# A change to a kernel

A Trainium2 kernel in Tile. Each change is traced through the code before it is run; then its result is given, and at the end why.

## The inputs

From the reference program:

~~~python
kernel_name = 'mk_gnn_preln_d1_gnn_r8_884bc8'
~~~

The reference program's inputs, by name, type and shape:

~~~text
x: float32 [12500, 128]
src: int32 [400000]
dst: int32 [400000]
edge_attr_32: float32 [400000, 32]
edge_weight1: float32 [400000, 1]
node_vec1: float32 [12500, 1]
L0_gnn_w_src: float32 [128, 128]
L0_gnn_b_src: float32 [128]
L0_gnn_w_dst: float32 [128, 128]
L0_gnn_fc_w1: float32 [32, 64]
L0_gnn_fc_b1: float32 [64]
L0_gnn_fc_w2: float32 [64, 64]
L0_gnn_fc_b2: float32 [64]
L0_gnn_fc_w3: float32 [64, 128]
L0_gnn_fc_b3: float32 [128]
L0_gnn_w_sep: float32 [128, 256]
L0_gnn_b_sep: float32 [256]
L0_gnn_alpha_dot: float32 [1, 8, 16]
L0_gnn_w_proj: float32 [128, 128]
L0_gnn_b_proj: float32 [128]
~~~

## The kernel

This version passes the check below. Parts that the changes do not touch are left out, as marked.

~~~python
from contextlib import ExitStack
import numpy as np
import concourse.bass as bass
import concourse.tile as tile
from concourse import mybir
from concourse.bass import ds
from concourse.masks import make_identity
from concourse._compat import with_exitstack
F32 = mybir.dt.float32
BF16 = mybir.dt.bfloat16
I32 = mybir.dt.int32
AF = mybir.ActivationFunctionType
ALU = mybir.AluOpType
AX = mybir.AxisListType
PSUM = bass.MemoryType.PSUM
DRAM = bass.MemoryType.DRAM
P = 128
C = 128
H = 8
RAD = 32
BANK = 512
FC = 64
ROW = C + H
RESTART = -(2.0**126)
SKIP = 2.0**20
LN_EPS = 1e-5
RP = 125
TPI = 125
SORT_T = 25
CH = 4
GRP = 16
T = 128
TS = 4
SEC = T * TS
W = 64
# ... lines 36 to 42 stand in the diff
    x, src, dst = a["x"], a["src"], a["dst"]
    ea, ew = a["edge_attr_32"], a["edge_weight1"]
    N, E = x.shape[0], src.shape[0]
    NB = -(-N // P)
    NT = E // P
    RC = E // RP
    NS = -(-E // SEC)
    NP = NS // 2
    NX = -(-NP // MP) * MP * PR
    assert NT * P == E and RC * RP == E and NT % TPI == 0 and NT % SORT_T == 0
    assert NB <= P and N < SKIP and E % T == 0 and NS % 34 == 0 and NP % 2 == 1
    dram = ctx.enter_context(tc.tile_pool(name="dram", bufs=1, space=DRAM))
    const = ctx.enter_context(tc.tile_pool(name="const", bufs=1))
    t_src = dram.tile([N, C], F32, name="t_src")
    t_dst = dram.tile([N + W, C], F32, name="t_dst")
    agg = dram.tile([N + W, ROW], F32, name="agg")
    xb = dram.tile([N, C], F32, name="xb")
    win = dram.tile([NS * W, ROW], F32, name="win")
    obs_d = dram.tile([2 * NS, ROW], F32, name="obs_d")
    ends_d = dram.tile([1, 2 * NS + 2], I32, name="ends_d")
    max_d = dram.tile([H, 2 * NS], F32, name="max_d")
    sc_d = [dram.tile([MP // 2, P, SEC], F32, name=f"sc_d{i}") for i in range(2)]
    dstp = dram.tile([E + 2, 1], I32, name="dstp")
    same = dram.tile([1, NX + 1], BF16, name="same")
    src_s = dram.tile([E, 1], I32, name="src_s")
    ew_s = dram.tile([E, 1], F32, name="ew_s")
    ea_s = dram.tile([E, RAD], F32, name="ea_s")
    NF = N // P
    tail = N - NF * P
    assert NB == NF + 1
    XG = 14
    groups = [(t, min(t + XG, NF)) for t in range(0, NF, XG)]
    x_v = x[0:NF * P, :].rearrange("(p t) c -> p t c", t=NF)
    xb_v = xb[0:NF * P, :].rearrange("(p t) c -> p t c", t=NF)
    quads = [(t, min(t + 4, NB)) for t in range(0, NB, 4)]
    Q = len(quads)
    def rows(t):
        return P if t < NF else tail
    def blocks(t0, t1):
        return [(P, t0, min(t1, NF))] * (t0 < NF) + [(tail, NF, NB)] * (t1 > NF)
    ident = const.tile([P, P], F32, name="ident")
    make_identity(nc, ident)
    eps = const.tile([P, 1], F32, name="eps")
    nc.vector.memset(eps, LN_EPS)
    ones = const.tile([P, P], F32, name="ones")
    nc.vector.memset(ones, 1.0)
    carry = const.tile([P, 3, 1], F32, name="carry")
    nc.vector.memset(carry, 0.0)
    bad = const.tile([1, 1], I32, name="bad")
    lane = const.tile([P, P], F32, name="lane")
    nc.gpsimd.iota(lane, pattern=[[1, P]], base=0, channel_multiplier=0,
                   allow_small_or_imprecise_dtypes=True)
    part = const.tile([P, 1], F32, name="part")
    nc.gpsimd.iota(part, pattern=[[0, 1]], base=0, channel_multiplier=1,
                   allow_small_or_imprecise_dtypes=True)
    part8 = const.tile([P, 1], F32, name="part8")
    nc.vector.tensor_scalar(part8, part, float(H), None, op0=ALU.mult)
    spread = const.tile([MQ, P], BF16, name="spread")
    below = const.tile([MQ, P], F32, name="below")
    nc.vector.tensor_scalar(below, lane[:MQ, :], part8[:MQ], None, op0=ALU.subtract)
    above = const.tile([MQ, P], F32, name="above")
    nc.vector.tensor_scalar(above, below, 0.0, None, op0=ALU.is_ge)
    nc.vector.scalar_tensor_tensor(spread, below, float(H), above, op0=ALU.is_lt, op1=ALU.mult)
    zc = 5
    assert N % RP == 0 and N // RP % zc == 0
    z = const.tile([RP, zc * ROW], F32, name="z")
    nc.gpsimd.memset(z, 0.0)
    base = const.tile([1, 2, NP], I32, name="base")
    def zero(i):
        av = agg[0:N, :].rearrange("(p t) c -> p (t c)", p=RP)
        nc.sync.dma_start(out=av[:, i * zc * ROW:(i + 1) * zc * ROW], in_=z)
        if i == 0:
            nc.sync.dma_start(out=agg[N:N + W, :], in_=z[:W, 0:ROW])
    NZ = N // RP // zc
    def mark():
        with tc.tile_pool(name="mark", bufs=1) as mp:
            cur = mp.tile([RP, RC], I32, name="cur")
            prev = mp.tile([RP, RC], I32, name="prev")
            nc.sync.dma_start(out=cur, in_=dstp[1:E + 1, :].rearrange("(p c) o -> p (c o)", p=RP))
            nc.sync.dma_start(out=prev, in_=dstp[0:E, :].rearrange("(p c) o -> p (c o)", p=RP))
# ... lines 123 to 126 left out
    with tc.tile_pool(name="node", bufs=2) as np_, tc.tile_pool(name="node1", bufs=1) as n1, \
# ... lines 128 to 191 left out
        assert NB % 2 == 0
# ... lines 193 to 216 left out
        def turn(i):
            t0, t1 = quads[i]
            h = hs.pop(i)
# ... lines 220 to 284 left out
        NE = 2 * NS
        NC = -(-NE // P)
        ids = const.tile([P, NC], I32, name="ids")
        def places():
            to = n1.tile([NC, 2, P], I32, name="to")
            nc.vector.memset(to, -1)
            for j in range(2):
                nc.sync.dma_start(out=to[0:NC - 1, j, :], in_=ends_d[:, 1 + j:1 + j + (NC - 1) * P]
                                  .rearrange("o (g p) -> (o g) p", p=P))
                nc.sync.dma_start(out=to[NC - 1:NC, j, 0:NE - (NC - 1) * P],
                                  in_=ends_d[:, 1 + j + (NC - 1) * P:1 + j + NE])
            on = n1.tile([NC, P], F32, name="on")
            nc.vector.tensor_tensor(on, to[:, 0, :], to[:, 1, :], op=ALU.is_equal)
            nc.vector.scalar_tensor_tensor(on, on, SKIP, to[:, 0, :], op0=ALU.mult, op1=ALU.add)
            pt = nps.tile([P, NC], F32, name="pb", bufs=1)
            nc.tensor.transpose(pt, on, ident[:NC, :NC])
# ... lines 301 to 304 left out
        tgt = const.tile([P, NP], F32, name="tgt")
# ... lines 306 to 381 left out
    def edges(src_r, ew_r, ea_t, key):
# ... lines 383 to 385 left out
        with tc.tile_pool(name=f"idx_{key}", bufs=1) as ip, \
                tc.tile_pool(name=f"ld_{key}", bufs=3) as lp, \
                tc.tile_pool(name=f"gt_{key}", bufs=6) as gp, \
                tc.tile_pool(name=f"sb_{key}", bufs=2) as sp, \
# ... lines 390 to 431 left out
            def front(c):
# ... lines 433 to 435 left out
                gs, gd = gathered.pop(c)
# ... lines 437 to 476 left out
            def scores(c):
                t0, n = chunks[c]
                w = n * P
                mT, al = fronts.pop(c)
# ... lines 481 to 485 left out
                if c:
                    last, lw = states[c - 1][0], chunks[c - 1][1] * P
                    nc.vector.tensor_copy(X[:, 0, 0:1], last[:, 0, lw:lw + 1])
# ... lines 489 to 498 left out
                nc.scalar.activation(ex[:, :, :w], ex[:, :, :w], AF.Exp)
                states[c] = (X, ex, mT)
            def sums(c):
# ... lines 502 to 508 left out
                if c:
                    last, lw = states[c - 1][0], chunks[c - 1][1] * P
                    ini = [last[:, k, lw:lw + 1] for k in (1, 2)]
# ... lines 512 to 539 left out
            NC = len(chunks)
            for g in range(2):
                loads(g)
            for c in range(min(4, NC)):
                gather(c)
            for c0 in range(0, NC + 4, 2):
                for c in (c0, c0 + 1):
                    if c < NC:
                        g, o = divmod(chunks[c][0], GRP)
                        if o == 0 and (g + 2) * GRP < TPI:
                            loads(g + 2)
                    if 4 <= c + 4 < NC:
                        gather(c + 4)
                for c in (c0, c0 + 1):
                    if c < NC:
                        front(c)
                for c in (c0 - 2, c0 - 1):
                    if 0 <= c < NC:
                        scores(c)
                for c in (c0 - 2, c0 - 1):
                    if 0 <= c < NC:
                        sums(c)
                for c in (c0 - 4, c0 - 3):
                    if 0 <= c < NC:
# ... lines 564 to 580 left out
            above = k1.tile([P, P], F32, name="above")
# ... lines 582 to 642 left out
                    at = k2.tile([P, NB], F32, name="at")
# ... lines 644 to 664 left out
    def windows():
# ... lines 666 to 669 left out
        assert tiles(NP - 1, 0) == TS and 0 < tiles(NP - 1, 1) < TS
        with tc.tile_pool(name="ps", bufs=1, space=PSUM) as pp, \
                tc.manual_schedule(), ExitStack() as held, ExitStack() as work:
            lp = held.enter_context(tc.tile_pool(name="ld", bufs=2, side="right"))
            sp = work.enter_context(tc.tile_pool(name="wk2", bufs=2))
# ... lines 675 to 677 left out
            eTs, h1s, h2s, ohT, m3, mr, mTs, als, S_all, sms, Ps, Pem, pvx, ohs, accs, xs, Ms, pms, p3s, rads, rel, locs, made = (
# ... lines 679 to 704 left out
            def prep_turn(u):
                rows = made.pop(u)
# ... lines 707 to 711 left out
            def loc_turn(u):
                o = BANK // 2 + u % 2 * P
                locs[u] = bank[:T, o:o + P]
                nc.tensor.transpose(locs[u], rel.pop(u), ident)
# ... lines 716 to 748 left out
            def split_md(k, i):
# ... lines 750 to 752 left out
                elif i == 1:
                    mr[k] = lp.tile([P, C], F32, name="mr")
                    nc.vector.tensor_sub(mr[k], md.pop(k), m3[k][:, 0, :])
                elif i == 2:
                    nc.scalar.copy(m3[k][:, 1, :], mr[k])
                else:
                    nc.vector.tensor_sub(m3[k][:, 2, :], mr.pop(k), m3[k][:, 1, :])
# ... lines 760 to 769 left out
            def e_T(k):
                ev = e_g.pop(k)
# ... lines 772 to 786 left out
            def mlp2(k):
                p2 = pp.tile([P, 2, BANK], F32, name="p3")
                h1 = h1s.pop(k)
# ... lines 790 to 808 left out
            def radial(k):
                p3 = p3s.pop(k)
                rads[k] = rad = sp.tile([C, PR], F32, name="rad", bufs=1)
                for f in range(2):
                    n = tiles(k, f) * T
                    s = slice(f * SEC, f * SEC + n)
                    nc.vector.scalar_tensor_tensor(rad[:, s], p3[:, f, 0:n], b3, w_g[k][:, s],
                                                   op0=ALU.add, op1=ALU.mult)
            def sources(k, f):
                pms[k, f] = pp.tile([C, SEC], F32, name=f"pm{f}")
                gs = gath.pop((k, f))
                for t in range(tiles(k, f)):
                    nc.tensor.matmul(pms[k, f][:, t * T:(t + 1) * T], gs[:, t, :], ident,
                                     start=(t == 0), stop=False, is_transpose=True, skip_group_check=True)
            def message(k):
                for j in range(3):
                    for f in range(2):
                        s, n = slice(f * W, (f + 1) * W), tiles(k, f) * T
                        nc.tensor.matmul(pms[k, f][:, 0:n], m3[k][s, j, :], ohT[k][s, 0:n],
                                         start=False, stop=(j == 2), skip_group_check=True)
                rad = rads.pop(k)
                mTs[k] = sp.tile([C, PR], F32, name="mT", bufs=LAG + 1)
                for f in range(2):
                    n = tiles(k, f) * T
                    s = slice(f * SEC, f * SEC + n)
                    nc.vector.scalar_tensor_tensor(mTs[k][:, s], pms.pop((k, f))[:, 0:n], b_n, rad[:, s],
                                                   op0=ALU.add, op1=ALU.mult)
            def alphas(k, f):
                pa = pp.tile([C, SEC], F32, name="pa")
                n = tiles(k, f) * T
                nc.tensor.matmul(pa[:, 0:n], w_a, mTs[k][:, f * SEC:f * SEC + n], start=True, stop=True)
                sl = sp.tile([C, SEC], F32, name="sl")
                nc.scalar.activation(sl[:, 0:n], pa[:, 0:n], AF.Silu, bias=b_a, scale=1.0)
                return pa[:, 0:n], sl[:, 0:n]
            def alphas_sum(k, f, pa, sl):
                al = sp.tile([C, SEC], F32, name="al", bufs=6)[:, 0:tiles(k, f) * T]
                nc.vector.scalar_tensor_tensor(al, pa, 0.25, sl, op0=ALU.mult, op1=ALU.add)
                als[2 * k + f] = al
            def scores(k):
                ps = pp.tile([P, SEC], F32, name="m1")
                js = range(4 if has(k) else 2)
                ns = [tiles(k - 1 + j // 2, j % 2) * T for j in js]
                for j in js:
                    nc.tensor.matmul(ps[32 * j:32 * j + 32, 0:ns[j]], w_s, als.pop(2 * k - 2 + j),
                                     start=True, stop=True)
                Sp = sp.tile([P, SEC], F32, name="Sp")
                m, b = k // MP, k % MP // 2
                if m == LAST_M:
                    if b == 0:
                        S_all[m] = sp.tile([P, SEC], F32, name="S")
                        nc.vector.memset(S_all[m], 0.0)
                    for j0 in range(0, len(ns), 2):
                        for n0, n1, j1 in ((0, ns[j0 + 1], j0 + 2), (ns[j0 + 1], ns[j0], j0 + 1)):
                            if n0 < n1:
                                q = slice(32 * j0, 32 * j1)
                                nc.scalar.activation(Sp[q, n0:n1], ps[q, n0:n1], AF.Identity, bias=b_s[q], scale=1.0)
                    for j in js:
                        q = 32 * b + H * j
                        nc.sync.dma_start(out=S_all[m][q:q + H, 0:ns[j]], in_=Sp[32 * j:32 * j + H, 0:ns[j]])
                    return
                nc.scalar.activation(Sp, ps, AF.Identity, bias=b_s, scale=1.0)
                nc.sync.dma_start(out=sc_d[m % 2][b], in_=Sp)
                if b == MP // 2 - 1:
                    S_all[m] = sp.tile([P, SEC], F32, name="S")
                    at = sc_d[m % 2][0]
                    at = bass.AP(at.tensor, at.offset, [[32 * SEC, MQ], [SEC, H], [1, SEC]])
                    nc.sync.dma_start(out=S_all[m], in_=at)
            def load_sm(m):
                sms[m] = sp.tile([MQ, SEC + 1], BF16, name="sm")
                at = same[0:1, m * MQ * SEC:m * MQ * SEC + 1]
                nc.sync.dma_start(out=sms[m], in_=bass.AP(at.tensor, at.offset, [[SEC, MQ], [1, SEC + 1]]))
            def spread_marks(m, o):
                pt = pp.tile([P, SEC], F32, name="m1")
                nc.tensor.matmul(pt, spread, sms[m][:, o:o + SEC], start=True, stop=True)
                return pt
            def softmax_up(m):
                Ms[m] = sp.tile([P, 2, SEC], F32, name="M")
                nc.vector.tensor_tensor_scan(Ms[m][:, 0, :], spread_marks(m, 0), S_all[m], RESTART,
                                             op0=ALU.add, op1=ALU.max)
            def softmax_down(m):
                M = Ms[m]
# ... lines 890 to 899 stand in the diff
                    for e, q0, q1, o in ((0, 0, n, 0), (1, 0, whole, SEC - 1),
                                         (1, whole, n, E - 1 - (NS - 1) * SEC)):
                        if q1 > q0:
                            at = max_d[0:1, (m * MQ + q0) * 2 + e:(m * MQ + q0) * 2 + e + 1]
                            at = bass.AP(at.tensor, at.offset, [[2, q1 - q0], [2 * NS, H], [1, 1]])
                            nc.sync.dma_start(out=at, in_=M[q0 * H:q1 * H, 1, o:o + 1])
            def softmax_T(m, i):
                pt = half[:T, :].rearrange("p (t q) -> p t q", t=TS // 2)
                t0 = i * (TS // 2)
                for t in range(TS // 2):
                    nc.tensor.transpose(pt[:, t, :], Ps[m][:, (t0 + t) * T:(t0 + t + 1) * T], ident)
                if i == 0:
                    Pem[m] = sp.tile([T, TS, MQ, H], F32, name="Pem")
                nc.scalar.copy(Pem[m][:, t0:t0 + TS // 2].rearrange("p t q h -> p t (q h)"), pt)
            def weights(c):
                pvx[c] = sp.tile([T, 2, TS, ROW], F32, name="pvx", bufs=3)
                q = c % MP * 2
                for f in range(2):
                    nc.scalar.copy(pvx[c][:, f, :, C:ROW], Pem[c // MP][:, :, q + f, :])
            def one_hot(c):
                loc = locs[c // 16]
                ohs[c] = sp.tile([T, 8, W], F32, name="oh", bufs=2)
                t0 = c % 16 * 8
                nc.vector.tensor_tensor(
                    ohs[c][:, :, 0:W - 1], lane[:T, 0:W - 1].unsqueeze(1).to_broadcast([T, 8, W - 1]),
                    loc[:, t0:t0 + 8].unsqueeze(2).to_broadcast([T, 8, W - 1]), op=ALU.is_equal)
                nc.vector.tensor_tensor(
                    ohs[c][:, :, W - 1].rearrange("p (f t) -> p f t", f=2),
                    loc[:, t0:t0 + 8].rearrange("p (f t) -> p f t", f=2),
                    far[:T, 2 * c:2 * c + 2].unsqueeze(2).to_broadcast([T, 2, TS]), op=ALU.is_equal)
            def values(c, f):
                V = pp.tile([T, TS, C], F32, name="V") if c < NP - LAG else \
                    pp.tile([T, TS, C], F32, name=f"pm{f}")
                n = tiles(c, f)
                for t in range(n):
                    o = f * SEC + t * T
                    nc.tensor.matmul(V[:, t, :], mTs[c][:, o:o + T], w_v, start=True, stop=True)
                q = c % MP * 2 + f
                nc.vector.tensor_mul(
                    pvx[c][:, f, 0:n, 0:C].rearrange("p t (h k) -> p t h k", h=H),
                    V[:, 0:n, :].rearrange("p t (h k) -> p t h k", h=H),
                    Pem[c // MP][:, 0:n, q, :].unsqueeze(3).to_broadcast([T, n, H, C // H]))
            def sums(c):
                acc = half[:, 0:ROW]
                for t in range(TS):
                    for f in range(2):
                        n = tiles(c, f)
                        if t < n:
                            nc.tensor.matmul(acc[f * W:(f + 1) * W, :], ohs[c][:, f * TS + t, :],
                                             pvx[c][:, f, t, :], start=(t == 0), stop=(t == n - 1),
                                             skip_group_check=True)
                ob = sp.tile([P, ROW], F32, name="ob", bufs=3)
                nc.vector.tensor_add(ob, acc, bare)
                accs[c] = ob
            def store_win(c):
                nc.sync.dma_start(out=win[c * P:(c + 1) * P, :], in_=accs[c])
            def store(c, f):
                at = nc.sync.value_load(base[0:1, f, c:c + 1])
                st = nc.sync.dma_start(out=agg[ds(at, W - 1), :], in_=accs[c][f * W:(f + 1) * W - 1, :])
                if 2 * c + 1 >= (NC - 1) * (P // 2):
                    tc.declare_no_dep(st.ins, group="combined", reason="its rows follow those of the blocks")
            def load_x(i):
                xs[i] = lp.tile([P, 4, C], F32, name="xs", bufs=1)
                for n, t0, t1 in blocks(*quads[i]):
                    o = quads[i][0]
                    nc.sync.dma_start(out=xs[i][:n, t0 - o:t1 - o, :],
                                      in_=x_v[:, t0:t1, :] if n == P else x[NF * P:N, :].unsqueeze(1))
            def add_x(i):
                t = xs.pop(i)
                for n, t0, t1 in blocks(*quads[i]):
                    u = t[:n, t0 - quads[i][0]:t1 - quads[i][0], :]
                    for j in range(t1 - t0):
                        nc.vector.tensor_add(u[:, j, :], u[:, j, :], b_out[:n])
                    nc.sync.dma_start(out=xb_v[:, t0:t1, :] if n == P else xb[NF * P:N, :].unsqueeze(1), in_=u)
            LAST_M = (NP - 1) // MP
            rows_w = win.rearrange("(s w) c -> s w c", w=W)
            nodes, differ, cuts, mxs, ups, des, rrs, tots = ({} for _ in range(8))
            SB = P // 4
            LATE = SB + LAG + 2
            def width(g):
                return min(P, NE - g * P)
            def small():
                return half.rearrange("p (k q) -> p k q", k=2)
            def block_load(g):
                w, e0 = width(g), g * P
                nodes[g] = sp.tile([P, P + 2], I32, name="node", bufs=1)
                nc.sync.dma_start(out=nodes[g][:, 0:w + 2], in_=ends_d[0:1, e0:e0 + w + 2].to_broadcast([P, w + 2]))
                mxs[g] = sp.tile([P, P], F32, name="mx", bufs=2)
                at = max_d[0:1, e0:e0 + 1]
                nc.sync.dma_start(out=mxs[g][:, 0:w], in_=bass.AP(
                    at.tensor, at.offset, [[NE, H], [0, C // H], [1, w]]))
            def block_rows(g):
                q = width(g) // 2
                s = g * (P // 2)
                rrs[g] = sp.tile([P, ROW], F32, name="rr", bufs=1)
                for i in range(2):
                    nc.sync.dma_start(out=rrs[g][i * q:(i + 1) * q, :], in_=rows_w[s:s + q, i * (W - 1), :])
            def block_maxima(g):
                w, node = width(g), nodes.pop(g)
                differ[g] = sp.tile([P, P + 1], BF16, name="differ", bufs=1)
                nc.vector.tensor_tensor(differ[g][:, 0:w], node[:, 1:w + 1], node[:, 0:w], op=ALU.not_equal)
                cuts[g] = sp.tile([P, P], BF16, name="cuts", bufs=1)
                nc.vector.tensor_scalar(cuts[g][:, 0:w], differ[g][:, 0:w], RESTART, None, op0=ALU.mult)
                ups[g] = sp.tile([P, P + 1], F32, name="up", bufs=2)
                if g:
                    nc.vector.tensor_copy(ups[g][:, 0:1], ups[g - 1][:, P:P + 1])
                else:
                    nc.vector.memset(ups[g][:, 0:1], 0.0)
                nc.vector.tensor_tensor_scan(ups[g][:, 1:1 + w], cuts[g][:, 0:w], mxs[g][:, 0:w],
                                             ups[g][:, 0:1] if g else RESTART, op0=ALU.add, op1=ALU.max)
            def block_factors(g):
                w, up, mx = width(g), ups[g], mxs[g][:, 0:width(g)]
                de = des[g] = sp.tile([P, P], F32, name="de", bufs=2)[:, 0:w]
# ... lines 1013 to 1021 stand in the diff
                nc.scalar.copy(rx[:w].rearrange("p (h k) -> p h k", h=H),
                               rr[:w, C:ROW].unsqueeze(2).to_broadcast([w, H, C // H]))
                pt = small()
# ... lines 1025 to 1030 stand in the diff
                                         pt[:, k, 0:w].rearrange("p (i s) -> p i s", i=2),
                                         mx[:, 0:w].rearrange("p (s i) -> p i s", i=2))
            def block_totals(g):
                w, de = width(g), des.pop(g)
                for k, r in enumerate(tots[g]):
                    nc.vector.tensor_tensor_scan(r[:, 0:w], de, r[:, 0:w],
                                                 tots[g - 1][k][:, P - 1:P] if g else 0.0, op0=ALU.mult, op1=ALU.add)
            def block_rows_out(g, ob):
                w = width(g)
                po = small().rearrange("p k q -> p (k q)")
                nc.tensor.transpose(po[:w, 0:C], tots[g][0][:, 0:w], ident)
                nc.tensor.matmul(po[:w, C:ROW], tots[g][1][:, 0:w], ident[:, 0:P:P // H], start=True, stop=True)
                nc.scalar.copy(ob[:w, :], po[:w, 0:ROW])
            def block_out(g):
                ob = sp.tile([P, ROW], F32, name="obk", bufs=1)
                block_rows_out(g, ob)
                nc.sync.dma_start(out=obs_d[g * P:(g + 1) * P, :], in_=ob)
            def scatter(g):
                w = width(g)
                st = nc.gpsimd.indirect_dma_start(
                    out=agg[0:N, :], in_=comb[g][:w, :], in_offset=None,
                    out_offset=bass.IndirectOffsetOnAxis(ap=ids[:w, g:g + 1], axis=0),
                    bounds_check=N - 1, oob_is_err=False)
                tc.declare_no_dep(st.ins, group="combined", reason="each node's row is written once")
                tc.add_to_no_dep_group("combined", st.ins)
            comb = {}
            def combined(g):
# ... lines 1058 to 1065 stand in the diff
            for k in range(2):
                load_e(k)
            def step(k):
                c = k - LAG
                if has(c - 2) and k <= NP:
                    store_win(c - 2)
                    store(c - 2, 0)
                if k % 16 == 4 and has(k + 12):
                    prep_load((k + 12) // 16)
                if k == 2:
                    prep_load(0)
                if has(k + 2):
                    load_w(k + 2)
                if has(k + 4):
                    load_md(k + 4)
                if k % 2 and has(k + 3):
                    load_d((k + 3) // 2)
                if has(k + 4) and (k + 4) % MP == 0:
                    load_sm((k + 4) // MP)
                if has(c - 2) and k <= NP:
                    store(c - 2, 1)
                if 0 <= 2 * k < NZ:
                    for i in range(2 * k, min(2 * k + 2, NZ)):
                        zero(i)
                if k % 16 == 8 and has(k + 8):
                    prep_turn((k + 8) // 16)
                if k == 4:
                    prep_make(0)
                if k % 16 == 7 and has(k + 9):
                    prep_make((k + 9) // 16)
                i, q = divmod(k - 40, MP)
                if 0 <= i < Q and q == 0:
                    load_x(i)
                if 0 <= i < Q and q == 7:
                    add_x(i)
                if k % 16 == LAG - 1 and has(k - LAG + 1):
                    loc_turn(k // 16)
                if has(k + 1):
                    split_md(k + 1, 0)
                m, r = divmod(k, MP)
                if k >= NP:
                    m, r = LAST_M + 1, k - NP + 1
                if has(c):
                    weights(c)
                    values(c, 0)
                if has(k - 1):
                    sl = alphas(k - 1, 0)
                if has(k):
                    sources(k, 0)
                if has(k + 2):
                    gather(k + 2, 0)
                if has(k + 1):
                    split_md(k + 1, 1)
                if has(k - 1):
                    alphas_sum(k - 1, 0, *sl)
                if has(k + 1):
# ... lines 1122 to 1127 stand in the diff
                    one_hot_T(k + 1)
                if has(k):
                    radial(k)
                if has(c - 1):
                    sums(c - 1)
                    if k >= NP:
                        store_win(c - 1)
                        store(c - 1, 0)
                        store(c - 1, 1)
                if has(c):
                    one_hot(c)
                if 0 <= k - 2 < NP - 1 and k % 2 == 1:
                    scores(k - 2)
# ... lines 1141 to 1150 stand in the diff
                    sources(k, 1)
                if has(k + 2):
                    gather(k + 2, 1)
                if has(k + 3):
                    e_T(k + 3)
                if has(k + 6) and k >= -4:
                    load_e(k + 6)
                if has(k + 1):
                    split_md(k + 1, 3)
                if has(k - 1) and k < NP:
# ... lines 1161 to 1177 stand in the diff
                step(k)
            held.close()
            tail_pool = held.enter_context(tc.tile_pool(name="fin1", bufs=1, side="right"))
            x_fin = tail_pool.tile([P, NB, C], F32, name="x_fin")
            x_loads = load_xb(x_fin)
            last = NC - 1
            def out_rows(g):
                block_rows_out(g, combined(g))
                scatter(g)
            jobs = {
# ... lines 1188 to 1201 stand in the diff
                if j in jobs:
                    jobs[j]()
                if 0 <= j - 2 < NC - 2:
                    nc.sync.dma_start(out=combined(j - 2), in_=obs_d[(j - 2) * P:(j - 1) * P, :])
                    scatter(j - 2)
                if j >= 3:
                    next(x_loads, None)
            for _ in x_loads:
                pass
            block_rows(last)
            block_columns(last)
            block_totals(last)
            out_rows(last)
            work.close()
            with tc.tile_pool(name="fin", bufs=3) as fp:
                final(fp, x_fin, lambda i: pp.tile([P, 4, P], F32, name=("pm0", "pm1", "V")[i % 3]),
                      lambda i: pp.tile([P, 4, C], F32, name=("p3", "pa", "m1")[i % 3]))
    XQ = 12
    out_v = out[0:NF * P, :].rearrange("(p t) c -> p t c", t=NF)
    agg_v = agg[0:NF * P, :].rearrange("(p t) c -> p t c", t=NF)
    def load_xb(x_fin):
        for t0, t1 in groups:
            nc.scalar.dma_start(out=x_fin[:, t0:t1, :], in_=xb_v[:, t0:t1, :])
            yield
        nc.scalar.dma_start(out=x_fin[:tail, NF, :], in_=xb[NF * P:N, :])
        yield
    def final(fp, x_fin, turned, product):
        starts = list(range(0, NB, XQ))
        gs, qs, qTs = {}, {}, {}
        def load_g(i):
            gs[i] = fp.tile([P, XQ, ROW], F32, name="g", bufs=len(starts))
            for n, t0, t1 in blocks(starts[i], min(starts[i] + XQ, NB)):
                o = starts[i]
                nc.sync.dma_start(out=gs[i][:n, t0 - o:t1 - o, :],
                                  in_=agg_v[:, t0:t1, :] if n == P else agg[NF * P:N, :].unsqueeze(1))
        def quotients(i):
            r = fp.tile([P, XQ, H], F32, name="r")
            qs[i] = fp.tile([P, XQ, C], F32, name="q")
            g = gs.pop(i)
            for n, t0, t1 in blocks(starts[i], min(starts[i] + XQ, NB)):
                s = slice(t0 - starts[i], t1 - starts[i])
                m = t1 - t0
                nc.vector.tensor_scalar(r[:n, s, :], g[:n, s, C:ROW], 1e-16, None, op0=ALU.add)
                nc.vector.reciprocal(r[:n, s, :], r[:n, s, :])
                nc.vector.tensor_mul(
                    qs[i][:n, s, :].rearrange("p t (h k) -> p (t h) k", h=H),
                    g[:n, s, 0:C].rearrange("p t (h k) -> p t h k", h=H),
                    r[:n, s, :].unsqueeze(3).to_broadcast([n, m, H, C // H]))
        def turn(i):
            t0, t1 = quads[i]
            q, o = qs[t0 // XQ], t0 // XQ * XQ
            pt = turned(i)
            for t in range(t0, t1):
                n = rows(t)
                nc.tensor.transpose(pt[:, t - t0, :n], q[:n, t - o, :], ident[:n, :n])
            w = (t1 - t0 - 1) * P + rows(t1 - 1)
            qTs[i] = fp.tile([P, 4, P], F32, name="qT")
            nc.scalar.copy(qTs[i].rearrange("p u n -> p (u n)")[:, :w], pt.rearrange("p u n -> p (u n)")[:, :w])
        def finish(i):
            t0, t1 = quads[i]
            qT = qTs.pop(i)
            py = product(i)
            for t in range(t0, t1):
                n = rows(t)
                nc.tensor.matmul(py[:n, t - t0, :], qT[:, t - t0, :n], w_proj, start=True, stop=True)
            for n, u0, u1 in blocks(t0, t1):
                y = x_fin[:n, u0:u1, :]
                nc.vector.tensor_add(y, py[:n, u0 - t0:u1 - t0, :], y)
                nc.sync.dma_start(out=out_v[:, u0:u1, :] if n == P else out[NF * P:N, :].unsqueeze(1), in_=y)
        for i in range(len(starts)):
            load_g(i)
        quotients(0)
        turn(0)
        for i in range(Q):
            if i % 3 == 1 and i // 3 + 1 < len(starts):
                quotients(i // 3 + 1)
            if i + 1 < Q:
                turn(i + 1)
            finish(i)
    unfit = nc.values_load(bad[0:1, 0:1], min_val=0, max_val=2 * E)
# ... lines 1282 to 1313 left out
                  lambda i: fps.tile([P, 4, C], F32, name="py"))
# ... lines 1315 to 1345 left out
~~~

## The check

Each version is built for the chip and then run in the instruction-level simulator with its race detector on. The run must end, and the outputs must be finite and agree with the reference within bounds. A version can fail by a data race, a semaphore race, a deadlock, NaN or inf, wrong values, a read of memory that it has not written, or a refusal by the build. The simulator fills memory that was never written with NaN and refuses most reads of bytes that still belong to an earlier tile. Tile gives a tile its slot at its first write; tiles of one tag take their slots in the order in which the code first writes them, while other ready work may be reordered; a deadlock over slots is found when the kernel is built.

## Change 1, to the kernel above

~~~diff
--- before.py
+++ after.py
@@ -36,7 +36,7 @@
 PR = 2 * SEC
 MP = 8
 MQ = 2 * MP
-LAG = 13
+LAG = 12
 @with_exitstack
 def gnn_kernel(ctx: ExitStack, tc: tile.TileContext, a: dict, out: bass.AP):
     nc = tc.nc
@@ -890,10 +890,11 @@
                 nc.vector.tensor_tensor_scan(M[:, 1, ::-1], spread_marks(m, 1)[:, ::-1], M[:, 0, ::-1], RESTART,
                                              op0=ALU.add, op1=ALU.max)
             def softmax_exp(m):
+                Ps[m] = sp.tile([P, SEC], F32, name="Pr", bufs=1)
+                nc.scalar.activation(Ps[m], Ms[m][:, 0, :], AF.Exp)
+            def softmax_sub(m):
                 M = Ms[m]
                 nc.vector.tensor_sub(M[:, 0, :], S_all[m], M[:, 1, :])
-                Ps[m] = sp.tile([P, SEC], F32, name="Pr", bufs=1)
-                nc.scalar.activation(Ps[m], M[:, 0, :], AF.Exp)
                 with nc.allow_non_contiguous_dma(reason="the maxima at the sections' ends"):
                     n = min(MQ, NS - m * MQ)
                     whole = MQ if n == MQ else n - 1
@@ -1013,9 +1014,10 @@
                 nc.vector.tensor_add(de, up[:, 0:w], cuts.pop(g)[:, 0:w])
                 nc.vector.tensor_sub(de, de, up[:, 1:1 + w])
                 nc.vector.tensor_sub(mx, mx, up[:, 1:1 + w])
-                nc.scalar.activation(de, de, AF.Exp)
+            def block_exp(g):
+                nc.scalar.activation(des[g], des[g], AF.Exp)
+                mx = mxs[g][:, 0:width(g)]
                 nc.scalar.activation(mx, mx, AF.Exp)
-                nc.vector.tensor_mul(mx[:, 1:w:2], mx[:, 1:w:2], differ.pop(g)[:, 1:w:2])
             def block_columns(g):
                 w, rr = width(g), rrs.pop(g)
                 rx = sp.tile([P, C], F32, name="rx", bufs=1)
@@ -1025,6 +1027,7 @@
                 nc.tensor.transpose(pt[:, 0, 0:w], rr[:w, 0:C], ident[:w, :w])
                 nc.tensor.transpose(pt[:, 1, 0:w], rx[:w, :], ident[:w, :w])
                 mx = mxs.pop(g)
+                nc.vector.tensor_mul(mx[:, 1:w:2], mx[:, 1:w:2], differ.pop(g)[:, 1:w:2])
                 tots[g] = [sp.tile([P, P], F32, name=n, bufs=2) for n in ("rn", "rd")]
                 for k, r in enumerate(tots[g]):
                     nc.vector.tensor_mul(r[:, 0:w].rearrange("p (s i) -> p i s", i=2),
@@ -1058,8 +1061,8 @@
                 comb[g] = tail_pool.tile([P, ROW], F32, name="comb", bufs=2)
                 return comb[g]
             stages = {0: lambda g: (block_load(g), block_rows(g)), 2: block_maxima, 4: block_factors,
-                      5: block_columns, 6: block_totals, 8: block_out}
-            assert LAST_M * MP == (NC - 1) * SB and NP - LAST_M * MP < MP and LATE + (NC - 3) * SB + 8 < NP
+                      6: block_columns, 7: block_totals, 9: block_out}
+            assert LAST_M * MP == (NC - 1) * SB and NP - LAST_M * MP < MP and LATE + (NC - 3) * SB + 9 < NP and (LATE + 5) % MP == 3
             def has(k):
                 return 0 <= k < NP
             prep[0] = idx0
@@ -1122,6 +1125,11 @@
                     split_md(k + 1, 2)
                 if has(k + 2):
                     mlp1(k + 2)
+                j, o = divmod(k - LATE, SB)
+                if has(k - MP) and r == 3:
+                    softmax_exp(m - 1)
+                    if 0 <= j < NC - 2 and o == 5:
+                        block_exp(j)
                 if has(k):
                     mlp3(k)
                 if has(k + 1):
@@ -1141,10 +1149,10 @@
                 if k == NP:
                     alphas_sum(k - 1, 1, *alphas(k - 1, 1))
                     scores(k)
+                if has(k - MP) and r == 2:
+                    softmax_up(m - 1)
                 if has(c):
                     values(c, 1)
-                if has(k - MP) and r == 4:
-                    softmax_T(m - 1, 0)
                 if has(k - 1) and k < NP:
                     sl = alphas(k - 1, 1)
                 if has(k):
@@ -1161,17 +1169,16 @@
                     alphas_sum(k - 1, 1, *sl)
                 if has(k):
                     message(k)
+                if has(k - MP) and r == 3:
+                    softmax_T(m - 1, 0)
                 if has(k + 1):
                     mlp2(k + 1)
-                if has(k - MP) and r == 4:
-                    softmax_T(m - 1, 1)
                 if has(k - MP):
                     if r == 2:
-                        softmax_up(m - 1)
+                        softmax_down(m - 1)
+                        softmax_sub(m - 1)
                     elif r == 3:
-                        softmax_down(m - 1)
-                        softmax_exp(m - 1)
-                j, o = divmod(k - LATE, SB)
+                        softmax_T(m - 1, 1)
                 if 0 <= j < NC - 2 and o in stages:
                     stages[o](j)
             for k in range(-5, NP):
@@ -1188,14 +1195,15 @@
                 0: lambda: block_load(last - 1),
                 1: lambda: block_maxima(last - 1),
                 2: lambda: block_factors(last - 1),
-                5: lambda: block_load(last),
-                6: lambda: block_maxima(last),
-                7: lambda: (block_factors(last), block_rows(last - 1)),
-                8: lambda: block_columns(last - 1),
-                9: lambda: block_totals(last - 1),
-                10: lambda: out_rows(last - 1),
+                3: lambda: block_exp(last - 1),
+                4: lambda: block_load(last),
+                5: lambda: block_maxima(last),
+                6: lambda: (block_factors(last), block_exp(last), block_rows(last - 1)),
+                7: lambda: block_columns(last - 1),
+                8: lambda: block_totals(last - 1),
+                9: lambda: out_rows(last - 1),
             }
-            assert SB * (NC - 1) + LAG + 1 == NP + 7
+            assert SB * (NC - 1) + LAG + 1 == NP + 6
             for k in range(NP, NP + LAG + 1):
                 step(k)
                 j = k - NP
~~~

### Trace

1. The diff, hunk by hunk:
 - LAG goes from 13 to 12. This touches the `mT` bufs (14 to 13), the `V`/`pm` choice, LATE (47 to 46), the loop end and the `loc_turn` step.
 - `softmax_exp` is split. `softmax_sub` does the subtract and the `max_d` stores, and `softmax_exp` does only the Exp into `Pr` (bufs=1).
 - `block_factors` loses its two Exps, now in `block_exp`. The multiply of `mx` by `differ` moves to `block_columns`.
 - The stages become 0, 2, 4, 6, 7, 9, and an assert is added.
 - In `step`, `softmax_exp`/`block_exp` come before `mlp3`, `softmax_up` before `values(c, 1)`, and both `softmax_T` halves go to r == 3.
 - The tail jobs are renumbered. The last block's load and maxima move one step earlier, and an exp job is added.

2. Sizes. The old assert gives 32(NC-1)+14 = NP+7, so NP = 32(NC-1)+7. NS % 34 == 0 makes NP a multiple of 17, and NC-1 = 12 is the smallest fit: NP = 391, NC = 13, LAST_M = 48. The new asserts hold: 48*8 = 12*32, 391-384 = 7 < 8, 46+320+9 = 375 < 391, (46+5) % 8 = 3, and 384+13 = 397 = NP+6.

3. Are the softmax weights ready for LAG 12? `weights(c)` for c = 8m runs at k = 8m+12, which is r = 4 of the next group. `Pem[m]` gets both halves at r = 3, one step earlier. In the drain, r = k-NP+1, so r = 2 is k = 392 and r = 3 is k = 393, while `weights(384)` comes at k = 396. `has(k - MP)` holds there (384, 385). The first trip has `softmax_up(0)` at k = 10, after `scores(7)` at k = 9 makes `S_all[0]`. This closes.

4. Does the split use the right bytes? `softmax_up` writes M[:, 0], `softmax_down` reads it and writes M[:, 1], `softmax_sub` overwrites M[:, 0], and the next step's Exp reads `Ms[m][:, 0, :]`. `M` has two buffers and the next group writes another one. `Pr` is last read by `softmax_T(m-1, 1)` at r = 3 and is next written eight steps later. The order is consistent.

5. Does the moved `softmax_up` catch an open `m1` bank? Its `spread_marks` tile is consumed at once by the scan. `scores` also reads its `m1` tile inside its own function. The printed users leave none open across that point. The bodies of `mlp1` and `one_hot_T` are left out.

6. Are the LAG-sized rings wide enough? `mTs[k]` is read last by `values(k, 1)` at step k+12, before `message(k+12)` allocates the thirteenth successor-or-equal. With 13 slots, live tiles k..k+12 fit. `loc_turn(0)` is at k = 11 and `one_hot(0)` at k = 12. `values` switches to `pm0`/`pm1` from c = 379, at k = 391, when `sources` has stopped after 390. `sums(390)` falls at k = 403, the last trip of range(391, 404).

7. The block stages in the main loop. For block 0: load at 46, maxima 48, factors 50, exp 51 (r = 3, so the nested condition is reached), columns 52, totals 53, out 55. Block 10 has exp at 371 and out at 375. `j, o` is set earlier in each step and is not reassigned before `stages[o](j)`. `block_rows(0)` at 46 needs window pair 31, stored at k = 31+14 = 45. `differ` has its last read at o = 6, and the next block writes it at o = 2 of the next 32. The main loop closes.

8. The tail, with last = 12. What lives in each single-slot tag?
 - `node`: maxima(11) is job 1 and load(12) is job 4, so it is free.
 - `cuts`: popped in factors(11) at job 2 and rewritten at job 5, so it is free.
 - `rr`: block_rows(11) is job 6, columns(11) job 7, and block_rows(12) comes after the loop, so it is free.
 - `mx`, `up`, `de` have two buffers for blocks 11 and 12, and block 10 is done by k = 375.
 - `differ`: allocated by `sp.tile([P, P + 1], BF16, name="differ", bufs=1)`, which the diff leaves alone.

9. Follow `differ`. Job 1 (k = 392): `block_maxima(11)` writes `differ[11]` into the one slot. Jobs 2 and 3 no longer read it for the mask, since the line `nc.vector.tensor_mul(mx[:, 1:w:2], mx[:, 1:w:2], differ.pop(g)[:, 1:w:2])` has left `block_factors`. Job 5 (k = 396): `block_maxima(12)` first writes `differ[12]` with `tensor_tensor(... not_equal)` on the vector engine. It needs the same slot. Job 7 (k = 398): `block_columns(11)` performs the read of `differ[11]`, also on the vector engine.

10. Can the read go ahead of the write? Its inputs are ready after job 3, so a reordering scheduler could hoist it. The whole region is inside `tc.manual_schedule()`, whose name and the hand-laid steps point to code order being kept. The Trainium skill states that VectorE is strict FIFO, so an instruction stuck at job 5 holds back job 7. `differ[12]` then waits for the release of `differ[11]`, whose last reader is queued behind it: a closed cycle. In the passing version the read was in `block_factors(11)` at job 2, ahead of maxima(12) at job 6, so one slot was enough there.

11. Could it appear as a stale read instead? The slot is released only after all accessors of `differ[11]`, the job 7 read included, so the write is not admitted over live bytes. It waits.

12. Remaining places. `block_exp` works on `des[g]`, the sliced [P, w] access, and on `mxs[g]`, still present until `block_columns` pops it. The bf16 mask against the fp32 `mx` is the same pairing as before. `max_d` for block 12 is written by `softmax_sub(48)` at k = 392 and read from job 4 at k = 395. None of these fails earlier.

13. Weighing: the one fault found is the single `differ` slot held across two tail blocks. It does not depend on data or timing once code order is kept, and a slot cycle is seen during the build. The forecast is a deadlock, with the only doubt being whether the scheduler lifts the `block_columns(11)` multiply above `block_maxima(12)`.

Verdict before the run: it deadlocks (chance of passing: 5 in 100).

### Result

The version deadlocked.

~~~text
DeadlockException: Deadlock detected!
Tile pm0_57970 (needed by I-57971, InstMatmult from kernel.py::937) is waiting for a slot of tag 'pm0' (without tag= or offset=, a tile's tag is its name) of pool 'ps' (bufs=1); all of that tag's slots are held by pm0_57920.
Tile differ_57904 (needed by I-57905, InstTensorTensor from kernel.py::1001) is waiting for a slot of tag 'differ' (without tag= or offset=, a tile's tag is its name) of pool 'wk2' (bufs=1); all of that tag's slots are held by differ_57720.
If the tiles on a line above must be live at the same time, raise bufs= for their tag or give some of them another tag.
  line 1351, in kernel: with tile.TileContext(nc) as tc:
~~~

## Trying a fix

Step 9 found it: `differ_57904` is block 12's mask, and `differ_57720`, block 11's, holds the one slot. The pm0 line follows from it: `pm0_57920` waits for its `tensor_mul` on the same blocked queue. A second slot keeps the mask multiply in `block_columns`.

~~~diff
--- before.py
+++ after.py
@@ -998,5 +998,5 @@
             def block_maxima(g):
                 w, node = width(g), nodes.pop(g)
-                differ[g] = sp.tile([P, P + 1], BF16, name="differ", bufs=1)
+                differ[g] = sp.tile([P, P + 1], BF16, name="differ", bufs=2)
                 nc.vector.tensor_tensor(differ[g][:, 0:w], node[:, 1:w + 1], node[:, 0:w], op=ALU.not_equal)
                 cuts[g] = sp.tile([P, P], BF16, name="cuts", bufs=1)
~~~

Only blocks 11 and 12 have live masks together, so two slots let job 5 write before job 7 reads. The added slot needs 258 bytes per partition before padding, while one fewer `mT` slot frees 4096. The single slots of `node`, `cuts` and `rr` are each read before reuse. The left-out lines and a later fault, hidden because the build stopped here, remain the main risk. Chance of passing: 86 in 100.

The patched version passed the check.

The pass confirms that one `differ` slot was the fault and that the `pm0` wait went with it; the patched version was not run on a chip. The patch cures the fault for the check and keeps the multiply in `block_columns`, at the price of a second small slot. The multiply could instead follow the Exp in `block_exp`, ahead of `block_maxima(last)`; this was not run, and it would give up the move to `block_columns`.

## Why change 1 failed

The deciding rule is the stated slot behaviour: a tag with one slot admits the next tile only after the last use of the earlier one. The Trainium skill's strict FIFO for VectorE fits it, since the waiting write stands ahead of that use in the same queue. Before the change the multiply stood in `block_factors(last - 1)`, ahead of `block_maxima(last)`, so one slot was enough.

On a chip. The build stops while the instructions are being ordered, so no program exists and nothing reaches a chip.

The trace in hindsight. The trace's forecast was right, by the right cause: steps 9 and 10 decided it.

Two statements are false. Step 4 says `Pr` "is next written eight steps later". For the last group it is six: the read for group 47 is at k = 387, and the drain's r = 3 falls at k = 393. That is still safe. Step 8 says that block 10 "is done by k = 375", but `block_maxima(11)` reads `ups[10]` at job 1 (k = 392). That read stands before job 5, where `ups[12]` is written, so this too does no harm.

Step 10 inferred from a name and from the hand-laid steps that `tc.manual_schedule()` keeps code order; the result settles its doubt about hoisting the multiply. Step 5 left the bodies of `mlp1` and `one_hot_T` open, and the patched version's pass shows no fault there. The trace did not foresee the `pm0` wait. It named no second fault, and the pass showed none.

To carry over. When a tile's last read moves to a later stage, list that tag's allocations in every caller, the hand-laid tail included, and find the tile that will need its slot: the next one with `bufs=1`. Check that the first write of that tile does not stand ahead of that read in the same queue, or ahead of something that the read waits for, where the code order is kept.
